# A change to a kernel

A Trainium2 kernel in raw Bass. Each change is traced through the code before it is run; then its result is given, and at the end why.

## The inputs

The reference program's inputs, by name, type and shape:

~~~text
x: float32 [128, 32, 256]
ctx_1024: float32 [128, 257, 256]
L0_xattn_Wq: float32 [256, 256]
L0_xattn_bq: float32 [256]
L0_xattn_Wk: float32 [256, 256]
L0_xattn_bk: float32 [256]
L0_xattn_Wv: float32 [256, 256]
L0_xattn_bv: float32 [256]
L0_xattn_Wo: float32 [256, 256]
L0_xattn_bo: float32 [256]
L0_attn_in_w: float32 [512, 256]
L0_attn_in_b: float32 [512]
L0_attn_conv_w: float32 [512, 1, 3]
L0_attn_conv_b: float32 [512]
L0_attn_x_proj_w: float32 [80, 512]
L0_attn_x_proj_b: float32 [80]
L0_attn_dt_w: float32 [512, 64]
L0_attn_dt_b: float32 [512]
L0_attn_A_log: float32 [512, 16]
L0_attn_D_param: float32 [512]
L0_attn_out_w: float32 [256, 512]
L0_attn_out_b: float32 [256]
L0_ffn_w_gate: float32 [1024, 256]
L0_ffn_w_up: float32 [1024, 256]
L0_ffn_w_down: float32 [256, 1024]
~~~

## The kernel

This version passes the check below. Parts that the changes do not touch are left out, as marked.

~~~python
import concourse.bass as bass
from concourse import mybir
from contextlib import ExitStack
SEQS, LEN, DIM, KEYS = 128, 32, 256, 257
INNER, STATES, RANK, HIDDEN = 512, 16, 64, 1024
P = 128
BLOCKS = 8
TOK = SEQS * LEN // BLOCKS
BSEQ = SEQS // BLOCKS
GROUPS = TOK // P
GSEQ = P // LEN
HALVES = DIM // P
TILES = INNER // P
KT = HIDDEN // P
CPT = 11
SLOTS = TILES * CPT
SIZES = (4,) * 8
COUNT = len(SIZES)
FIRST_GROUP = [sum(SIZES[:b]) for b in range(COUNT + 1)]
BG = 4
EPS = 1e-5
MAGIC = 12582912.0
SCALE = DIM ** -0.5
DROWS = RANK + 1
XROWS = DROWS + STATES
A, B, D, E = range(4)
KEY_ORDER = (("t", 0), ("t", 1), ("n", 0), ("t", 2), ("n", 1), ("t", 3), ("n", 2), ("n", 3))
FIRST_KEYS = ((("t", 0), 0), (("t", 1), 1), (("n", 0), 3), (("t", 2), 2), (("n", 1), 4), (("n", 2), 5),
              (("t", 3), 0), (("n", 3), 1))
def _key_loads():
    loads, last, turn = [], {}, 0
    for b in range(COUNT):
        loads.append([])
        for (kind, g), buffer in FIRST_KEYS if b == 0 else [(k, (turn + i) % 3) for i, k in enumerate(KEY_ORDER)]:
            loads[b].append((kind, g, buffer, last.get(buffer)))
            last[buffer] = (b, kind, g)
        turn += len(KEY_ORDER) if b else 0
    return loads
KEY_LOADS = _key_loads()
KEY_BUFFER = {(b, kind, g): buffer for b in range(COUNT) for kind, g, buffer, _ in KEY_LOADS[b]}
PREP_P = 9
KB_AT = 260
Y_AT = 0
LEAD = {"scalar": 1, "gpsimd": 3, "vector": 0, "tensor": -1}
PREPARE = [
    ("vo_rep", [7]),
    ("vo_evac", [47]),
    ("abs_sum", [51, 51, 52, 53]),
    ("vo", [5]),
    ("mixer_weights", [14]),
    ("quantise", [5, 21, 53, 53]),
    ("qk", [2]),
    ("scales", [57]),
    ("total", [41]),
]
FIRST = [
# ... lines 57 to 97 left out
SECOND = [
# ... lines 99 to 139 left out
PRE = [
# ... lines 141 to 181 left out
PRE_END = [
# ... lines 183 to 214 left out
    ("silu", [61, 67, 67, 67]),
    ("rstd1", [0]),
    ("b_load", [80, 82, 85, 87]),
    ("xn1", [5]),
    ("p_last", [14, 26, 30, 38]),
    ("score", [6, 11, 24, 27]),
    ("times_u", [82, 82, 85, 85]),
    ("rstd2", [52]),
]
POST_FIRST = [
    ("h_evac", [32, 35, 73, 79]),
    ("down", [32, 60, 75, 82]),
    ("y_last", [0]),
    ("x_evac", [13]),
    ("scale_x", [12]),
    ("tanh", [14, 16, 19, 24, 41, 46, 58, 68]),
    ("x_max", [9]),
    ("out_proj", [2, 2]),
    ("x2", [4, 5]),
    ("h_turn", [29, 33, 72, 78]),
    ("scale_h", [21, 33, 69, 75]),
    ("h_max", [19, 31, 54, 71]),
    ("x_turn", [7]),
    ("stats3", [6]),
    ("h_floor", [20, 31, 58, 72]),
    ("gate", [15, 17, 19, 28, 43, 45, 57, 68]),
    ("h_scale", [22, 32, 67, 73]),
    ("hidden", [16, 18, 20, 30, 43, 50, 63, 69]),
    ("up", [10, 14, 17, 23, 37, 44, 51, 65]),
    ("rstd3", [4]),
    ("xn3", [9]),
    ("finish", [31, 63, 77, 86]),
]
POST = [
    ("h_evac", [32, 35, 73, 79]),
    ("down", [32, 60, 75, 82]),
    ("y_last", [0]),
    ("x_evac", [13]),
    ("scale_x", [12]),
    ("tanh", [14, 16, 19, 24, 41, 46, 58, 68]),
    ("x_max", [9]),
    ("out_proj", [2, 2]),
    ("x2", [4, 5]),
    ("h_turn", [29, 33, 72, 78]),
    ("scale_h", [21, 33, 69, 75]),
    ("h_max", [19, 31, 54, 71]),
    ("x_turn", [7]),
    ("stats3", [6]),
    ("h_floor", [20, 31, 58, 72]),
    ("gate", [15, 17, 19, 28, 43, 45, 57, 68]),
    ("h_scale", [22, 32, 67, 73]),
    ("hidden", [16, 18, 20, 30, 43, 50, 63, 69]),
    ("up", [10, 14, 17, 23, 37, 44, 51, 65]),
    ("rstd3", [4]),
    ("xn3", [9]),
    ("finish", [31, 63, 77, 86]),
]
POST_END = [
    ("h_evac", [32, 35, 73, 79]),
    ("down", [32, 60, 75, 82]),
    ("y_last", [0]),
    ("x_evac", [13]),
    ("scale_x", [12]),
    ("tanh", [14, 16, 19, 24, 41, 46, 58, 68]),
    ("x_max", [9]),
    ("gate", [15, 17, 19, 28, 43, 45, 57, 68]),
    ("out_proj", [2, 2]),
    ("x2", [4, 5]),
    ("h_turn", [29, 33, 72, 78]),
    ("scale_h", [21, 33, 69, 75]),
    ("h_max", [19, 31, 54, 71]),
    ("x_turn", [7]),
    ("stats3", [6]),
# ... lines 288 to 295 left out
LAST = [
# ... lines 297 to 319 left out
TAIL = [
    ("out_ahead", [70, 71, 74, 76]),
]
WARM = {
# ... lines 324 to 329 left out
def _scan_slots():
    table = []
    for m in range(TILES):
        pair, single = ((0, 2), (1, 0))[m % 2]
        for i in range(CPT // 2):
            table += [(m, 3 * i, 2, pair), (m, 3 * i + 2, 1, single)]
        table.append((m, STATES - 1, 1, (0, 2)[m % 2]))
    return table
SCAN = _scan_slots()
PAIRED = (2, 4, 6)
PAIR_LAG = 4
SUMS = [[k for k in range(CPT) if k + 2 * (k in PAIRED) == c] for c in range(CPT)]
SUM_SLOTS = [c for c in range(CPT) if SUMS[c]]
def sums_to(g):
    m, c = divmod(g, CPT)
    return m * len(SUM_SLOTS) + SUM_SLOTS.index(c + 2 * (c in PAIRED)) + 1
def pairs_to(g):
    m, c = divmod(g, CPT)
    return m * len(PAIRED) + PAIRED.index(c) + 1
def slots_to(n):
    return next(c + 1 for c in range(CPT) if SCAN[c][1] <= n < SCAN[c][1] + SCAN[c][2])
def _agenda(*tables):
    found = {step: [] for step in range(2 * SLOTS)}
    for stage, parts in tables:
        for step in range(2 * SLOTS):
            for part, at in parts:
                found[step] += [(stage, part, g) for g, when in enumerate(at) if when == step]
    return found
AGENDA = [
# ... lines 359 to 366 left out
def perceiver_layer(nc, t, out):
    f32, bf16 = mybir.dt.float32, mybir.dt.bfloat16
    ALU, ACT, AX = mybir.AluOpType, mybir.ActivationFunctionType, mybir.AxisListType
    ctx = ExitStack()
    with ctx:
        def sb(name, shape, dt=f32):
            return ctx.enter_context(nc.sbuf_tensor(name, shape, dt))
        per_block = {}
        def sem(name, per, groups=0):
            s = ctx.enter_context(nc.semaphore(name))
            per_block[id(s)] = (s, per, groups)
            return s
        def reach(eng, s, block, count):
            _, per, groups = per_block[id(s)]
            value = per * (FIRST_GROUP[block] // groups if groups else block) + count
            if value > 0:
                eng.wait_ge(s, value)
        def after(eng, s, block, count):
            if count > 0:
                reach(eng, s, block, count)
        ident = sb("ident", [P, P])
# ... lines 388 to 396 left out
        up_q = sb("up_q", [P, HALVES, HIDDEN], bf16)
        down_q = sb("down_q", [P, KT, DIM], bf16)
        q_bias = sb("q_bias", [P, HALVES])
        kb_col = sb("kb_col", [P, HALVES])
        kb_const = sb("kb_const", [P, 1])
        vo_row = sb("vo_row", [P, DIM])
        ob_row = sb("ob_row", [P, DIM])
        cols = sb("cols", [P, 10, TILES])
        IN_B, CONV_B, D_SKIP, TAP0, TAP1, TAP2, MID, FIRST, LAST, TAP_B = range(10)
        neg_a = sb("neg_a", [P, TILES, STATES])
        xp_b = sb("xp_b", [XROWS, 1])
        ffn_s = sb("ffn_s", [P, 3])
        eps4 = sb("eps4", [P, GROUPS])
        magic = sb("magic", [P, 1])
        unmagic = sb("unmagic", [P, 1])
        ones = sb("ones", [P, P])
        neg1 = sb("neg1", [P, GROUPS])
        pw = sb("pw", [P, GROUPS])
        x_in = [sb(f"x_in{i}", [P, GROUPS, DIM]) for i in range(4)]
        u = [sb(f"u{i}", [P, TILES, TOK]) for i in range(2)]
        delta = sb("delta", [P, TILES, TOK])
        w = sb("w", [P, TILES, TOK])
        brep = sb("brep", [P, STATES, TOK])
        state = [sb(f"state{c}", [P, SCAN[c][2] * TOK]) for c in range(CPT)]
        keys = [sb(f"keys{i}", [P, GSEQ * HALVES * KEYS]) for i in range(3)] + [
            k[:, :, :].rearrange("p m t -> p (m t)") for k in (u[1], w, delta)]
        def keys_t(b, g):
            return keys[KEY_BUFFER[b, "t", g]][:, :].rearrange("p (s h k) -> p s h k", s=GSEQ, h=HALVES)
        def keys_n(b, g):
            return keys[KEY_BUFFER[b, "n", g]][:, 0:GSEQ * 2 * DIM].rearrange("p (s k d) -> p s k d", s=GSEQ, k=2)
        keys_l = [sb(f"keys_l{i}", [P, DIM]) for i in range(2)]
        xn_t = sb("xn_t", [P, HALVES, TOK])
        soft = sb("soft", [P, TILES, TOK])
        q_t = soft[:, 0:HALVES, :]
        xn = soft[:, HALVES:, :].rearrange("p h t -> p (h t)").rearrange("p (g d) -> p g d", g=GROUPS)
        z_t = xn[:, :, :].rearrange("p g d -> p (g d)").rearrange("p (h t) -> p h t", h=HALVES)
        probs = [sb(f"probs{i}", [P, KEYS]) for i in range(2)]
        p_last = sb("p_last", [P, GSEQ])
        p_t = sb("p_t", [P, 2, P])
        pl_t = sb("pl_t", [P, P])
        z = sb("z", [P, DIM])
        x_dbl = sb("x_dbl", [XROWS, TOK])
        xq_t = sb("xq_t", [P, HALVES, TOK], bf16)
        sg = [sb(f"sg{i}", [P, TOK]) for i in range(2)]
        hid = [sb(f"hid{i}", [P, HIDDEN]) for i in range(2)]
        xn3 = hid[0][:, :].rearrange("p (g d) -> p g d", g=GROUPS)
        hq_t = sb("hq_t", [P, KT, P], bf16)
        raw = [sb(f"raw{k}", [P, GROUPS, 6]) for k in range(3)]
        mv = [sb(f"mv{k}", [P, GROUPS, 2]) for k in range(3)]
        ve = [sb(f"ve{k}", [P, GROUPS]) for k in range(3)]
        rstd = [sb(f"rstd{k}", [P, GROUPS]) for k in range(3)]
        nm = [sb(f"nm{k}", [P, GROUPS]) for k in range(3)]
        nmr = [sb(f"nmr{k}", [P, GROUPS]) for k in range(3)]
        kb = sb("kb", [P, GROUPS])
        mx = sb("mx", [P, GROUPS])
        nmx = sb("nmx", [P, GROUPS])
        ebias = sb("ebias", [P, GROUPS])
        esum = sb("esum", [P, GROUPS])
        rsum = sb("rsum", [P, GROUPS])
        sx = sb("sx", [P, GROUPS])
        ag = sb("ag", [P, GROUPS])
        hs = sb("hs", [P, GROUPS])
        hm = sb("hm", [P, GROUPS])
        hfloor = sb("hfloor", [P, GROUPS])
        ht = sb("ht", [P, GROUPS])
        sh = sb("sh", [P, GROUPS])
        beta = sb("beta", [P, GROUPS])
        wait_v = sb("wait_v", [P, 1])
        acc = ctx.enter_context(nc.psum_tensor("acc", [P, TOK], f32))
        decay = ctx.enter_context(nc.psum_tensor("decay", [P, 3 * BSEQ, LEN], f32))
        bank = ctx.enter_context(nc.psum_tensor("bank", [P, 4, TOK], f32))
        stage = brep[:, :, :].rearrange("p n t -> p (n t)")
        wq_s = stage[:, 0:2 * DIM].rearrange("p (o d) -> p o d", o=2)
        wk_s = stage[:, 512:1024].rearrange("p (o d) -> p o d", o=2)
        wv_s = stage[:, 1024:1536].rearrange("p (o d) -> p o d", o=2)
        bias_s = stage[:, 1536:1542].rearrange("p (o d) -> p o d", o=3)
        bk_rep = stage[:, 1544:1800].rearrange("p (o m) -> p o m", o=2)
        bv_rep = stage[:, 1800:2056].rearrange("p (o m) -> p o m", o=2)
        sums = stage[:, 2184:2187]
# ... lines 476 to 478 left out
        a_loaded = sem("a_loaded", 0)
# ... lines 480 to 519 left out
        ebias_ready = sem("ebias_ready", 1, 1)
        probs_ready = sem("probs_ready", 1, 1)
        rsum_ready = sem("rsum_ready", 1, 1)
        p_last_ready = sem("p_last_ready", 1, 1)
        p_turned = sem("p_turned", 1, 1)
        p_t_ready = sem("p_t_ready", 1, 1)
        z_done = sem("z_done", 1, 1)
        z_ready = sem("z_ready", 1, 1)
        z_turned = sem("z_turned", 1, 1)
        z_t_ready = sem("z_t_ready", 1, 1)
        attn_done = sem("attn_done", 1, 2)
        x1_ready = sem("x1_ready", 1, 2)
        h_done = sem("h_done", TILES)
        h_ready = sem("h_ready", TILES)
        tap0_done = sem("tap0_done", TILES)
        tap2_done = sem("tap2_done", TILES)
        u_ready = sem("u_ready", TILES)
        xp_done = sem("xp_done", 1)
        x_dbl_ready = sem("x_dbl_ready", 1)
        dt_done = sem("dt_done", TILES)
        delta_ready = sem("delta_ready", TILES)
        w_done = sem("w_done", TILES)
        decay_ready = sem("decay_ready", SLOTS)
        input_ready = sem("input_ready", SLOTS)
        scan_done = sem("scan_done", SLOTS)
        paired = sem("paired", TILES * len(PAIRED))
        summed = sem("summed", TILES * len(SUM_SLOTS))
        y_ready = sem("y_ready", TILES)
# ... lines 548 to 569 left out
        block = ctx.enter_context(nc.Block())
        def slots(engine, j, par, pre, scan, post):
            for step in range(2 * SLOTS):
                slot, second = divmod(step, 2)
                at = slot + LEAD[engine]
                if second and at < 0 and post:
                    yield "chunk", j - 2, at + SLOTS, par
                if second and 0 <= at < SLOTS and scan:
                    yield "chunk", j - 1, at, 1 - par
                if second and at >= SLOTS and pre:
                    yield "chunk", j, at - SLOTS, par
                for stage, part, g in AGENDA[j][step]:
                    if stage == "post":
                        yield part, j - 2, g, par
                    elif stage == "tail":
                        yield part, j - 1, g, 1 - par
                    else:
                        yield part, j, g, par
        def ffn_banks(g, scan):
            return (A, B) if scan or g % 2 == 0 else (D, E)
        def att_banks(g, scan):
            return (D, E) if scan or g % 2 == 0 else (A, B)
        def phases(phase, eng):
            for j in range(COUNT + 2):
                phase(j, j % 2, j < COUNT, 1 <= j <= COUNT, j >= 2)
        @block.sync
        def _(sp):
# ... lines 597 to 600 left out
            def load_mixer_weights():
                sp.dma_start(ob_row[:, :], t["out_b"].partition_broadcast(P)).then_inc(w_loaded, 16)
                sp.dma_start(cols[:, 0:MID, :], t["cols"]).then_inc(w_loaded, 16)
                sp.dma_start(neg_a[:, :, :], t["A_log"]).then_inc(w_loaded, 16)
                sp.dma_start(xp_b[:, :], t["x_proj_b"]).then_inc(w_loaded, 16)
                sp.dma_start(in_w[:, :, :], t["in_wT"]).then_inc(w_loaded, 16)
                sp.dma_start(xp_w[:, :, :], t["x_proj_wT"]).then_inc(w_loaded, 16)
                sp.dma_start(dt_w[:, :], t["dt_wT"]).then_inc(w_loaded, 16)
                sp.dma_start(out_w[:, :, :], t["out_wT"]).then_inc(w_loaded, 16)
            def load_ffn_weights():
                sp.dma_start(ffn_f[0], t["w_gateT"]).then_inc(f_loaded[0], 16)
                sp.dma_start(ffn_f[1], t["w_upT"]).then_inc(f_loaded[1], 16)
                sp.dma_start(ffn_f[2], t["w_downT0"]).then_inc(f_loaded[2], 16)
                sp.dma_start(ffn_f[3], t["w_downT1"]).then_inc(f_loaded[3], 16)
            def phase(j, par, pre, scan, post):
                def pairs(b):
                    for i in range(SIZES[b] // 2):
                        at, second = divmod(FIRST_GROUP[b] // 2 + i, 2)
                        yield slice(2 * i, 2 * i + 2), at, slice(2 * second, 2 * second + 2)
# ... lines 620 to 632 left out
                def load_last_row(b, g, loaded):
                    if b == 0 and g < 2:
                        sp.wait_ge(prep_p, PREP_P)
                    else:
                        reach(sp, z_done, *((b, g - 1) if g >= 2 else (b - 1, GROUPS - 1 + g)))
                    sp.dma_start(keys_l[g % 2][0:GSEQ, :], t["keys_l"][FIRST_GROUP[b] + g]).then_inc(loaded, 16)
                if pre:
# ... lines 640 to 659 left out
                    if j:
                        reach(sp, b_loaded[BG - 1], j - 1, 16)
                    sp.dma_start(t["b_scratch"][:, 0:SIZES[j] * P], x_dbl[DROWS:XROWS, 0:SIZES[j] * P]).then_inc(b_stored, 16)
                if post:
                    b = j - 2
# ... lines 665 to 671 left out
        def _(pool):
# ... lines 673 to 681 left out
            pool.wait_ge(prep_p, PREP_P)
            def rsqrt(k, block_):
                n = slice(0, SIZES[block_])
                reach(pool, moments_ready[k], block_, SIZES[block_])
                nc.gpsimd.tensor_tensor(ve[k][:, n], mv[k][:, n, 1], eps4[:, n], ALU.add).then_inc(var_ready[k], 1)
                nc.gpsimd.tensor_tensor(nm[k][:, n], mv[k][:, n, 0], neg1[:, n], ALU.mult).then_inc(nm_ready[k], 1)
                reach(pool, var_ready[k], block_, 1)
                nc.gpsimd.tensor_tensor(rstd[k][:, n], ve[k][:, n], pw[:, n], ALU.pow).then_inc(rstd_ready[k], 1)
                reach(pool, nm_ready[k], block_, 1)
                reach(pool, rstd_ready[k], block_, 1)
                nc.gpsimd.tensor_tensor(nmr[k][:, n], nm[k][:, n], rstd[k][:, n], ALU.mult).then_inc(nmr_ready[k], 1)
            def add_row(k, block_, x, row):
                n = SIZES[block_]
                nc.gpsimd.tensor_tensor(x[:, 0:n, :], x[:, 0:n, :], row[:, :].unsqueeze(1).to_broadcast((P, n, DIM)),
                                        ALU.add).then_inc(res_biased[k], 1)
            def quantise(i):
                to = (gate_q[:, :, :].rearrange("p h n -> p (h n)"), up_q[:, :, :].rearrange("p h n -> p (h n)"),
                      down_q[:, 0:KT // 2, :].rearrange("p k n -> p (k n)"),
                      down_q[:, KT // 2:KT, :].rearrange("p k n -> p (k n)"))[i]
                n = min(i, 2)
                pool.wait_ge(scales_ready, 1)
                nc.gpsimd.tensor_scalar(ffn_f[i], ffn_f[i], inv_s[:, n:n + 1], MAGIC, ALU.mult, ALU.add)\
                    .then_inc(quantising, 1)
                pool.wait_ge(quantising, 2 * i + 1)
                nc.gpsimd.tensor_scalar(ffn_f[i], ffn_f[i], -MAGIC, 1.0, ALU.add, ALU.mult).then_inc(quantising, 1)
                pool.wait_ge(quantising, 2 * i + 2)
                nc.gpsimd.tensor_scalar(to, ffn_f[i], 1.0, -1.0, ALU.min, ALU.max).then_inc(quantised, 1)
            def phase(j, par, pre, scan, post):
                for part, b, g, odd in slots("gpsimd", j, par, pre, scan, post):
                    groups, tok = SIZES[b], SIZES[b] * P
                    if part == "chunk":
# ... lines 713 to 725 left out
                        nc.gpsimd.tensor_tensor(
                            state[g % CPT][:, 0:count * tok].rearrange("p (c t) -> p c t", c=count),
                            w[:, m, 0:tok].unsqueeze(1).to_broadcast((P, count, tok)),
                            brep[:, n:n + count, 0:tok], ALU.mult).then_inc(input_ready, 1)
                        done = g - PAIR_LAG
                        if done >= 0 and done % CPT in PAIRED:
# ... lines 732 to 761 left out
        def _(act):
            act.dma_start(x_in[0][:, :, :], t["x"][0]).then_inc(x_loaded, 16 * (GROUPS // 2))
            act.dma_start(ident[:, :], t["ident"]).then_inc(a_loaded, 16)
            act.dma_start(own_seq[:, :], t["own_seq"]).then_inc(a_loaded, 16)
            act.dma_start(bias_s[:, 2, :], t["bv"]).then_inc(v_loaded, 16)
            act.dma_start(wv_s, t["Wv"]).then_inc(v_loaded, 16)
            act.dma_start(o_w[:, :, :], t["WoT"]).then_inc(v_loaded, 16)
            act.dma_start(vo_row[:, :], t["bo"].partition_broadcast(P)).then_inc(v_loaded, 16)
            act.wait_ge(prep_p, PREP_P)
            nc.scalar.activation(esum[:, 0:1], eps4[:, 0:1], ACT.Exp).then_inc(prep_a, 1)
            def phase(j, par, pre, scan, post):
                def normed(k, block_, x, to):
                    reach(act, nmr_ready[k], block_, 1)
                    for i in range(SIZES[block_]):
                        nc.scalar.activation(to[:, i, :], x[:, i, :], ACT.Identity, bias=nmr[k][:, i:i + 1],
                                             scale=rstd[k][:, i:i + 1]).then_inc(xn_ready[k], 1)
                for part, b, g, odd in slots("scalar", j, par, pre, scan, post):
                    groups, tok = SIZES[b], SIZES[b] * P
                    if part == "chunk":
                        m, n, count, to = SCAN[g]
                        if g % CPT == 0:
                            reach(act, delta_ready, b, m + 1)
                        reach(act, scan_done, b, g - 1)
                        if g < 2:
                            reach(act, zeroed, 0, 1)
                        d = delta[:, m, 0:tok].rearrange("p (q l) -> p q l", l=LEN)[:, :, 1:LEN]
                        for i in range(count):
                            q = to * BSEQ + i * groups * GSEQ
                            last = nc.scalar.activation(decay[:, q:q + groups * GSEQ, 1:LEN], d, ACT.Exp,
                                                        scale=neg_a[:, m, n + i:n + i + 1])
                        last.then_inc(decay_ready, 1)
                    elif part == "mixer_weights":
                        act.wait_ge(w_loaded, 16 * 8)
                        nc.scalar.activation(neg_a[:, :, :], neg_a[:, :, :], ACT.Exp).then_inc(prep_a, 1)
                        act.wait_ge(prep_a, 2)
                        nc.scalar.activation(neg_a[:, :, :], neg_a[:, :, :], ACT.Copy, scale=-1.0).then_inc(prep_a, 1)
                        act.wait_ge(prep_a, 3)
                        act.wait_ge(cols_ready, 1)
                    elif part == "xn3":
                        if b:
                            reach(act, hq_turned, b - 1, 2 * SIZES[b - 1])
                        normed(2, b, x_in[b % 4], xn3)
                    elif part == "scale_x":
                        reach(act, alphas_ready, b, 1)
                        for i in range(groups):
                            nc.scalar.activation(xn3[:, i, :], xn3[:, i, :], ACT.Identity, bias=magic[:, 0:1],
                                                 scale=sx[:, i:i + 1]).then_inc(x_scaled, 1)
                    elif part == "x_evac":
                        for h in range(HALVES):
# ... lines 811 to 813 left out
                    elif part == "tanh":
                        reach(act, gate_done, b, g + 1)
                        after(act, hid_ready, b, g - 1)
                        nc.scalar.activation(sg[g % 2][:, :], bank[:, ffn_banks(g // 2, scan)[0], :], ACT.Tanh,
                                             scale=ag[:, g // 2:g // 2 + 1]).then_inc(gate_tanh, 1)
                    elif part == "scale_h":
                        reach(act, hscale_ready, b, g + 1)
                        nc.scalar.activation(hid[g % 2][:, :], hid[g % 2][:, :], ACT.Identity, bias=magic[:, 0:1],
                                             scale=sh[:, g:g + 1]).then_inc(h_scaled, 1)
                    elif part == "h_evac":
                        after(act, down_done, b, g)
# ... lines 825 to 846 left out
                    elif part == "exp":
                        reach(act, ebias_ready, b, g + 1)
                        after(act, p_turned, b, g - 1)
                        nc.scalar.activation(probs[g % 2][:, :], bank[:, att_banks(g, scan)[0], 0:KEYS], ACT.Exp,
                                             bias=ebias[:, g:g + 1], scale=SCALE,
                                             accum_out=esum[:, g:g + 1]).then_inc(probs_ready, 1)
                    elif part == "p_last":
                        reach(act, probs_ready, b, g + 1)
                        after(act, p_turned, b, g)
                        nc.scalar.activation(p_last[:, :], own_seq[:, :], ACT.Copy,
                                             scale=probs[g % 2][:, KEYS - 1:KEYS]).then_inc(p_last_ready, 1)
                    elif part == "p_evac":
                        reach(act, p_turned, b, g + 1)
# ... lines 860 to 870 left out
                    elif part == "zt_evac":
                        reach(act, z_turned, b, g + 1)
                        nc.scalar.activation(z_t[:, :, g * P:(g + 1) * P],
                                             bank[:, att_banks(g, scan)[1], DIM:2 * DIM].rearrange("p (h t) -> p h t", h=HALVES),
                                             ACT.Copy).then_inc(z_t_ready, 1)
                    elif part == "u_evac":
                        reach(act, h_done, b, g + 1)
                        h = bank[:, (D, E)[g % 2], 0:tok].rearrange("p (q l) -> p q l", l=LEN)
                        to = u[par][:, g, 0:tok].rearrange("p (q l) -> p q l", l=LEN)
                        tap = cols[:, TAP1, g:g + 1]
                        nc.scalar.activation(to[:, :, 1:LEN - 1], h[:, :, 1:LEN - 1], ACT.Identity,
                                             bias=cols[:, TAP_B, g:g + 1], scale=tap)
                        nc.scalar.activation(to[:, :, 0:1], h[:, :, 0:1], ACT.Identity,
                                             bias=cols[:, FIRST, g:g + 1], scale=tap)
                        nc.scalar.activation(to[:, :, LEN - 1:LEN], h[:, :, LEN - 1:LEN], ACT.Identity,
                                             bias=cols[:, LAST, g:g + 1], scale=tap).then_inc(h_ready, 1)
                    elif part == "silu":
                        reach(act, tap2_done, b, g + 1)
                        nc.scalar.activation(u[par][:, g, 0:tok], u[par][:, g, 0:tok], ACT.Silu).then_inc(u_ready, 1)
                    elif part == "x_dbl":
                        reach(act, xp_done, b, 1)
                        reach(act, b_stored, b, 0)
                        nc.scalar.activation(x_dbl[:, 0:tok], bank[0:XROWS, D, 0:tok], ACT.Identity,
                                             bias=xp_b[:, 0:1]).then_inc(x_dbl_ready, 1)
                    elif part == "b_load":
                        n = STATES // BG
                        if b == 0 and g == 0:
                            act.wait_ge(quantised, 4)
                        reach(act, b_stored, b, 16)
                        if b:
                            reach(act, input_ready, b - 1, SLOTS - CPT + slots_to((g + 1) * n - 1))
                        act.dma_start(brep[:, g * n:(g + 1) * n, 0:tok],
                                      t["b_scratch"][g * n:(g + 1) * n, 0:tok].partition_broadcast(P))\
                            .then_inc(b_loaded[g], 16)
                    elif part == "softplus":
# ... lines 906 to 915 left out
        def _(dve):
            link_count = [0]
            def link(ins):
                link_count[0] += 1
                ins.then_inc(prep_v, 1)
                dve.wait_ge(prep_v, link_count[0])
# ... lines 922 to 927 left out
            def qk():
                dve.wait_ge(prep_mm, 1)
                nc.vector.tensor_copy(qk_w[:, :, :].rearrange("p h d -> p (h d)"), bank[:, A, :])
                nc.vector.tensor_copy(q_bias[:, :], acc[:, 0:HALVES])
                nc.vector.tensor_copy(kb_col[:, :], acc[:, 4:4 + HALVES])
                nc.vector.tensor_copy(kb_const[:, :], acc[:, 8:9]).then_inc(w_ready, 1)
                dve.wait_ge(w_ready, 1)
            def vo_rep():
                dve.wait_ge(v_loaded, 16 * 4)
                for i in range(2):
                    nc.vector.tensor_scalar(bv_rep[:, i, :], ones[:, :], bias_s[:, 2, i:i + 1], None, ALU.mult)\
                        .then_inc(reps_ready, 1)
            def vo_evac():
                dve.wait_ge(prep_mm, 2)
                nc.vector.tensor_copy(vo_w[:, :, :].rearrange("p h d -> p (h d)"), bank[:, B, :])
                nc.vector.tensor_tensor(vo_row[:, :], acc[:, 0:DIM], vo_row[:, :], ALU.add).then_inc(w_ready, 1)
            def mixer_weights():
                dve.wait_ge(w_loaded, 16 * 8)
                link(nc.vector.tensor_tensor(cols[:, MID, :], cols[:, TAP1, :], cols[:, IN_B, :], ALU.mult))
                link(nc.vector.tensor_tensor(cols[:, MID, :], cols[:, MID, :], cols[:, CONV_B, :], ALU.add))
                link(nc.vector.tensor_tensor(cols[:, FIRST, :], cols[:, TAP2, :], cols[:, IN_B, :], ALU.mult))
                link(nc.vector.tensor_tensor(cols[:, LAST, :], cols[:, TAP0, :], cols[:, IN_B, :], ALU.mult))
                link(nc.vector.tensor_tensor(cols[:, LAST, :], cols[:, LAST, :], cols[:, MID, :], ALU.add))
                link(nc.vector.tensor_tensor(cols[:, TAP_B, :], cols[:, LAST, :], cols[:, FIRST, :], ALU.add))
                nc.vector.tensor_tensor(cols[:, FIRST, :], cols[:, FIRST, :], cols[:, MID, :], ALU.add)\
                    .then_inc(cols_ready, 1)
                dve.wait_ge(cols_ready, 1)
            def abs_sum(i):
                dve.wait_ge(f_loaded[i], 16)
                to = (sums[:, 0:1], sums[:, 1:2], sums[:, 2:3], inv_s[:, 0:1])[i]
                link(nc.vector.tensor_reduce(to, ffn_f[i], AX.X, ALU.add, apply_absolute_value=True))
                if i == 3:
                    nc.vector.tensor_tensor(sums[:, 2:3], sums[:, 2:3], inv_s[:, 0:1], ALU.add)\
                        .then_inc(total_ready, 1)
            def scales():
                dve.wait_ge(prep_mm, 3)
                link(nc.vector.tensor_scalar(ffn_s[:, :], acc[:, 0:3], 1.0 / (HIDDEN * DIM), 1e-5,
                                             ALU.mult, ALU.max))
                nc.vector.reciprocal(inv_s, ffn_s[:, :]).then_inc(scales_ready, 1)
                dve.wait_ge(scales_ready, 1)
                link(nc.vector.tensor_scalar(ffn_s[:, 0:1], ffn_s[:, 0:1], 0.5, None, ALU.mult))
            def phase(j, par, pre, scan, post):
                def stats(k, block_, x):
                    n = SIZES[block_]
                    for i in range(n):
                        nc.vector.bn_stats(raw[k][:, i, :], x[:, i, :]).then_inc(stats_done[k], 1)
                    reach(dve, stats_done[k], block_, n)
                    nc.vector.memset(wait_v[:, :], 0.0)
                    for i in range(n):
                        nc.vector.bn_aggr(mv[k][:, i, :], raw[k][:, i, :]).then_inc(moments_ready[k], 1)
                def y(block_, odd, m):
                    n = SIZES[block_] * P
                    reach(dve, summed, block_, (m + 1) * len(SUM_SLOTS))
                    nc.vector.scalar_tensor_tensor(u[odd][:, m, 0:n], u[odd][:, m, 0:n], cols[:, D_SKIP, m:m + 1],
                                                   acc[:, 0:n], ALU.mult, ALU.add).then_inc(y_ready, 1)
                for part, b, g, odd in slots("vector", j, par, pre, scan, post):
                    groups, tok = SIZES[b], SIZES[b] * P
                    if part == "chunk":
                        m, n, count, of = SCAN[g]
                        reach(dve, decay_ready, b, g + 1)
                        reach(dve, input_ready, b, g + 1)
                        flat = state[g % CPT][:, 0:count * tok]
                        by = decay[:, of * BSEQ:of * BSEQ + count * groups * GSEQ, :].rearrange("p q l -> p (q l)")
                        nc.vector.tensor_tensor_scan(flat, by, flat, 0.0, ALU.mult, ALU.add).then_inc(scan_done, 1)
                        if g % CPT == Y_AT and m:
                            y(b, odd, m - 1)
                    elif part == "qk":
                        qk()
                    elif part == "vo_rep":
                        vo_rep()
                    elif part == "vo_evac":
                        vo_evac()
                    elif part == "mixer_weights":
                        mixer_weights()
                    elif part == "abs_sum":
                        abs_sum(g)
                    elif part == "scales":
                        scales()
# ... lines 1006 to 1015 left out
                    elif part == "x_max":
# ... lines 1017 to 1021 left out
                        reach(dve, xmax_done, b, 1)
                        nc.vector.tensor_scalar(low, top, 1e-5, 1.0 / 127.0, ALU.max, ALU.mult).then_inc(xclip_done, 1)
                        reach(dve, xclip_done, b, 1)
                        nc.vector.reciprocal(sx[:, n], low).then_inc(alphas_ready, 1)
                        nc.vector.tensor_scalar(ag[:, n], low, ffn_s[:, 0:1], None, ALU.mult)\
                            .then_inc(alphas_ready, 1)
                        nc.vector.tensor_scalar(low, low, ffn_s[:, 1:2], None, ALU.mult)\
                            .then_inc(alphas_ready, 1)
                        reach(dve, alphas_ready, b, 3)
                        nc.vector.tensor_tensor(hs[:, n], low, ag[:, n], ALU.mult).then_inc(alphas_ready, 1)
                        reach(dve, alphas_ready, b, 4)
                        nc.vector.reciprocal(low, hs[:, n]).then_inc(alphas_ready, 1)
                        reach(dve, alphas_ready, b, 5)
                        nc.vector.tensor_scalar(hfloor[:, n], low, 1e-5, None, ALU.mult).then_inc(alphas_ready, 1)
                    elif part == "gate":
                        reach(dve, gate_tanh, b, g + 1)
                        up_a = ffn_banks(g // 2, scan)[0]
                        nc.vector.scalar_tensor_tensor(sg[g % 2][:, :], sg[g % 2][:, :], 1.0, bank[:, up_a, :],
                                                       ALU.add, ALU.mult).then_inc(gated, 1)
                    elif part == "hidden":
                        reach(dve, gated, b, g + 1)
# ... lines 1043 to 1052 left out
                    elif part == "h_floor":
                        reach(dve, hmax_done, b, g + 1)
                        nc.vector.tensor_scalar(ht[:, g:g + 1], hm[:, g:g + 1], hfloor[:, g:g + 1], 1.0 / 127.0,
                                                ALU.max, ALU.mult).then_inc(hclip_done, 1)
                    elif part == "h_scale":
                        reach(dve, hclip_done, b, g + 1)
                        nc.vector.reciprocal(sh[:, g:g + 1], ht[:, g:g + 1]).then_inc(hscale_ready, 1)
                        nc.vector.tensor_scalar(beta[:, g:g + 1], ht[:, g:g + 1], hs[:, g:g + 1], ffn_s[:, 2:3],
                                                ALU.mult, ALU.mult).then_inc(beta_ready, 1)
                    elif part == "finish":
                        reach(dve, down_done, b, g + 1)
                        reach(dve, beta_ready, b, g + 1)
                        r = x_in[b % 4][:, g, :]
                        nc.vector.scalar_tensor_tensor(r, bank[:, ffn_banks(g, scan)[0], 0:DIM], beta[:, g:g + 1],
                                                       r, ALU.mult, ALU.add).then_inc(out_ready, 1)
                    elif part == "y_last":
                        y(b, par, TILES - 1)
                    elif part == "stats1":
                        reach(dve, x_loaded, b, 16 * (groups // 2))
                        stats(0, b, x_in[b % 4])
                    elif part == "stats2":
                        reach(dve, x1_ready, b, groups // 2)
                        stats(1, b, x_in[b % 4])
                    elif part == "s_max":
                        reach(dve, scores_done, b, g + 1)
                        one = slice(g, g + 1)
                        if g == 0:
                            nc.vector.tensor_scalar(kb[:, 0:groups], bank[:, D, KB_AT:KB_AT + groups], kb_const[:, 0:1], None,
                                                    ALU.add).then_inc(kb_ready, 1)
                        nc.vector.tensor_reduce(mx[:, one], bank[:, att_banks(g, scan)[0], 0:KEYS], AX.X, ALU.max)\
                            .then_inc(max_done, 1)
# ... lines 1084 to 1089 left out
                    elif part == "s_bias":
                        one = slice(g, g + 1)
                        reach(dve, nmax_done, b, g + 1)
                        nc.vector.tensor_scalar(ebias[:, one], kb[:, one], SCALE, nmx[:, one],
                                                ALU.mult, ALU.add).then_inc(ebias_ready, 1)
                    elif part == "p_sum":
                        reach(dve, probs_ready, b, g + 1)
                        nc.vector.reciprocal(rsum[:, g:g + 1], esum[:, g:g + 1]).then_inc(rsum_ready, 1)
                    elif part == "x1":
                        reach(dve, attn_done, b, g + 1)
                        if g == 0:
                            reach(dve, res_biased[0], b, 1)
                        r = x_in[b % 4][:, 2 * g:2 * g + 2, :].rearrange("p g d -> p (g d)")
                        nc.vector.tensor_tensor(r, bank[:, (D, E)[g], :], r, ALU.add).then_inc(x1_ready, 1)
                    elif part in ("tap0", "tap2"):
                        h = bank[:, (D, E)[g % 2], 0:tok].rearrange("p (q l) -> p q l", l=LEN)
                        to = u[par][:, g, 0:tok].rearrange("p (q l) -> p q l", l=LEN)
                        if part == "tap0":
                            reach(dve, h_ready, b, g + 1)
                            nc.vector.scalar_tensor_tensor(to[:, :, 1:LEN], h[:, :, 0:LEN - 1], cols[:, TAP0, g:g + 1],
                                                           to[:, :, 1:LEN], ALU.mult, ALU.add).then_inc(tap0_done, 1)
                        else:
                            reach(dve, tap0_done, b, g + 1)
                            nc.vector.scalar_tensor_tensor(to[:, :, 0:LEN - 1], h[:, :, 1:LEN], cols[:, TAP2, g:g + 1],
                                                           to[:, :, 0:LEN - 1], ALU.mult, ALU.add).then_inc(tap2_done, 1)
            phases(phase, dve)
        @block.tensor
        def _(pe):
            def mm(o, l, r, first=True, last=True):
                return nc.tensor.matmul(o, l, r, start=first, stop=last)
            def keep_warm(n):
                for _ in range(n):
                    mm(decay[:, 2 * BSEQ:2 * BSEQ + BSEQ // 2, 1:LEN], ones[:, :],
                       ones[:, 0:LEN - 1].unsqueeze(1).to_broadcast((P, BSEQ // 2, LEN - 1)))
# ... lines 1124 to 1139 left out
            def phase(j, par, pre, scan, post):
                halves = turned = downs = 0
                def out_tile(m, i, odd):
                    return mm(bank[:, (D, E)[i // 2], (i % 2) * DIM:(i % 2 + 1) * DIM],
                              u[odd][:, m, i * P:(i + 1) * P], out_w[:, m, :], m == 0 and i % 2 == 0,
                              m == TILES - 1 and i % 2 == 1)
                def a_free(b):
                    after(pe, gated, b, halves)
                    after(pe, hq_t_ready, b, 2 * turned)
                    after(pe, out_ready, b, downs)
                def b_free(b):
                    after(pe, hid_ready, b, halves)
                    after(pe, hq_t_ready, b, 2 * turned)
                for part, b, g, odd in slots("tensor", j, par, pre, scan, post):
# ... lines 1154 to 1156 left out
                    if part == "chunk":
                        m, c = divmod(g, CPT)
                        if c == 0:
                            reach(pe, y_ready, b, m)
                        for k in SUMS[c]:
                            s = m * CPT + k
                            if k in PAIRED:
                                reach(pe, paired, b, pairs_to(s))
                            else:
                                reach(pe, scan_done, b, s + 1)
                            for i in range(1 if k in PAIRED else SCAN[s][2]):
                                last = mm(acc[:, 0:tok], ident[:, :], state[s % CPT][:, i * tok:(i + 1) * tok],
                                          k == 0 and i == 0, k == CPT - 1)
                        if SUMS[c]:
                            last.then_inc(summed, 1)
                    elif part == "vo":
                        pe.wait_ge(v_loaded, 16 * 4)
                        for h in range(HALVES):
                            for o in range(2):
                                mm(bank[:, B, h * DIM:(h + 1) * DIM], wv_s[:, o, h * P:(h + 1) * P], o_w[:, o, :],
                                   o == 0, o == 1)
                        pe.wait_ge(reps_ready, 4)
                        pe.wait_ge(w_ready, 1)
                        for o in range(2):
                            last = mm(acc[:, 0:DIM], bv_rep[:, o, :], o_w[:, o, :], o == 0, o == 1)
                        last.then_inc(prep_mm, 1)
                    elif part == "total":
                        pe.wait_ge(total_ready, 1)
                        pe.wait_ge(w_ready, 2)
                        mm(acc[:, 0:3], ones[:, :], sums).then_inc(prep_mm, 1)
                    elif part == "out_proj":
                        if g == 0:
# ... lines 1189 to 1263 left out
                    elif part in ("turn1", "turn2"):
                        k = int(part[-1]) - 1
                        reach(pe, xn_ready[k], b, groups)
                        if b == 0:
                            pe.wait_ge(a_loaded, 16 * 2)
                        if k == 0:
                            reach(pe, delta_ready, b, 0)
# ... lines 1271 to 1303 left out
                    elif part == "p_turn":
# ... lines 1305 to 1309 left out
                        for k in range(2):
                            nc.tensor.transpose(bank[:, to, k * P:(k + 1) * P], probs[g % 2][:, k * P:(k + 1) * P],
                                                ident[:, :])
                        nc.tensor.transpose(bank[0:GSEQ, to, 2 * P:3 * P], p_last[:, :], ident[:, :]).then_inc(p_turned, 1)
                    elif part == "attend":
                        reach(pe, p_t_ready, b, g + 1)
# ... lines 1316 to 1358 left out
                    elif part == "dt":
                        reach(pe, x_dbl_ready, b, 1)
                        after(pe, delta_ready, b, g - 1)
                        mm(bank[:, (D, E)[g % 2], 0:tok], dt_w[:, g * P:(g + 1) * P], x_dbl[0:DROWS, 0:tok]).then_inc(dt_done, 1)
            phases(phase, pe)
def _layouts(a):
# ... lines 1365 to 1367 left out
    def rows(m, parts):
        return m.reshape(parts, P, -1).transpose(1, 0, 2)
    def col(v):
        return v.reshape(TILES, P).T
# ... lines 1372 to 1397 left out
def kernel(**inputs):
# ... lines 1399 to 1404 left out
    t = {k: nc.dram_tensor(f"in_{k}", v.shape, mybir.dt.from_np(v.dtype), kind="ExternalInput").ap()
         for k, v in laid.items()}
    t["x1_scratch"] = nc.dram_tensor("x1_scratch", (BLOCKS, P, GROUPS, DIM), f32).ap()
    t["b_scratch"] = nc.dram_tensor("b_scratch", (STATES, TOK), f32).ap()
    out = nc.dram_tensor("out", (BLOCKS, P, GROUPS, DIM), f32, kind="ExternalOutput").ap()
# ... lines 1410 to 1413 left out
~~~

## The check

Each version is built for the chip and then run in the instruction-level simulator with its race detector on. The run must end, and the outputs must be finite and agree with the reference within bounds. A version can fail by a data race, a semaphore race, a deadlock, NaN or inf, wrong values, a read of memory that it has not written, or a refusal by the build. The simulator fills memory that was never written with NaN and refuses most reads of bytes that still belong to an earlier tile.

## Change 1, to the kernel above

~~~diff
--- before.py
+++ after.py
@@ -40,7 +40,7 @@
 KEY_BUFFER = {(b, kind, g): buffer for b in range(COUNT) for kind, g, buffer, _ in KEY_LOADS[b]}
 PREP_P = 9
 KB_AT = 260
-Y_AT = 0
+Y_AT = 2
 LEAD = {"scalar": 1, "gpsimd": 3, "vector": 0, "tensor": -1}
 PREPARE = [
     ("vo_rep", [7]),
@@ -224,7 +224,7 @@
 POST_FIRST = [
     ("h_evac", [32, 35, 73, 79]),
     ("down", [32, 60, 75, 82]),
-    ("y_last", [0]),
+    ("y_last", [2]),
     ("x_evac", [13]),
     ("scale_x", [12]),
     ("tanh", [14, 16, 19, 24, 41, 46, 58, 68]),
@@ -248,7 +248,7 @@
 POST = [
     ("h_evac", [32, 35, 73, 79]),
     ("down", [32, 60, 75, 82]),
-    ("y_last", [0]),
+    ("y_last", [2]),
     ("x_evac", [13]),
     ("scale_x", [12]),
     ("tanh", [14, 16, 19, 24, 41, 46, 58, 68]),
@@ -272,7 +272,7 @@
 POST_END = [
     ("h_evac", [32, 35, 73, 79]),
     ("down", [32, 60, 75, 82]),
-    ("y_last", [0]),
+    ("y_last", [2]),
     ("x_evac", [13]),
     ("scale_x", [12]),
     ("tanh", [14, 16, 19, 24, 41, 46, 58, 68]),
@@ -406,6 +406,7 @@
         neg_a = sb("neg_a", [P, TILES, STATES])
         xp_b = sb("xp_b", [XROWS, 1])
         ffn_s = sb("ffn_s", [P, 3])
+        skip = sb("skip", [P, TILES, P])
         eps4 = sb("eps4", [P, GROUPS])
         magic = sb("magic", [P, 1])
         unmagic = sb("unmagic", [P, 1])
@@ -434,8 +435,8 @@
         p_last = sb("p_last", [P, GSEQ])
         p_t = sb("p_t", [P, 2, P])
         pl_t = sb("pl_t", [P, P])
-        z = sb("z", [P, DIM])
-        x_dbl = sb("x_dbl", [XROWS, TOK])
+        x_dbl = sb("x_dbl", [P, TOK])
+        z = x_dbl[:, 0:DIM]
         xq_t = sb("xq_t", [P, HALVES, TOK], bf16)
         sg = [sb(f"sg{i}", [P, TOK]) for i in range(2)]
         hid = [sb(f"hid{i}", [P, HIDDEN]) for i in range(2)]
@@ -447,20 +448,8 @@
         rstd = [sb(f"rstd{k}", [P, GROUPS]) for k in range(3)]
         nm = [sb(f"nm{k}", [P, GROUPS]) for k in range(3)]
         nmr = [sb(f"nmr{k}", [P, GROUPS]) for k in range(3)]
-        kb = sb("kb", [P, GROUPS])
-        mx = sb("mx", [P, GROUPS])
-        nmx = sb("nmx", [P, GROUPS])
-        ebias = sb("ebias", [P, GROUPS])
-        esum = sb("esum", [P, GROUPS])
-        rsum = sb("rsum", [P, GROUPS])
-        sx = sb("sx", [P, GROUPS])
-        ag = sb("ag", [P, GROUPS])
-        hs = sb("hs", [P, GROUPS])
-        hm = sb("hm", [P, GROUPS])
-        hfloor = sb("hfloor", [P, GROUPS])
-        ht = sb("ht", [P, GROUPS])
-        sh = sb("sh", [P, GROUPS])
-        beta = sb("beta", [P, GROUPS])
+        small = sb("small", [P, 14, GROUPS])
+        kb, mx, nmx, ebias, esum, rsum, sx, ag, hs, hm, hfloor, ht, sh, beta = (small[:, i, :] for i in range(14))
         wait_v = sb("wait_v", [P, 1])
         acc = ctx.enter_context(nc.psum_tensor("acc", [P, TOK], f32))
         decay = ctx.enter_context(nc.psum_tensor("decay", [P, 3 * BSEQ, LEN], f32))
@@ -529,6 +518,7 @@
         z_t_ready = sem("z_t_ready", 1, 1)
         attn_done = sem("attn_done", 1, 2)
         x1_ready = sem("x1_ready", 1, 2)
+        skip_ready = sem("skip_ready", 0, 0)
         h_done = sem("h_done", TILES)
         h_ready = sem("h_ready", TILES)
         tap0_done = sem("tap0_done", TILES)
@@ -775,6 +765,10 @@
                     for i in range(SIZES[block_]):
                         nc.scalar.activation(to[:, i, :], x[:, i, :], ACT.Identity, bias=nmr[k][:, i:i + 1],
                                              scale=rstd[k][:, i:i + 1]).then_inc(xn_ready[k], 1)
+                def y(block_, odd, m):
+                    n = SIZES[block_] * P
+                    reach(act, summed, block_, (m + 1) * len(SUM_SLOTS))
+                    nc.scalar.activation(u[odd][:, m, 0:n], acc[:, 0:n], ACT.Copy).then_inc(y_ready, 1)
                 for part, b, g, odd in slots("scalar", j, par, pre, scan, post):
                     groups, tok = SIZES[b], SIZES[b] * P
                     if part == "chunk":
@@ -790,8 +784,16 @@
                             last = nc.scalar.activation(decay[:, q:q + groups * GSEQ, 1:LEN], d, ACT.Exp,
                                                         scale=neg_a[:, m, n + i:n + i + 1])
                         last.then_inc(decay_ready, 1)
+                        if g % CPT == Y_AT and m:
+                            y(b, odd, m - 1)
+                    elif part == "y_last":
+                        y(b, par, TILES - 1)
                     elif part == "mixer_weights":
                         act.wait_ge(w_loaded, 16 * 8)
+                        act.wait_ge(a_loaded, 16 * 2)
+                        for m in range(TILES):
+                            nc.scalar.activation(skip[:, m, :], ident[:, :], ACT.Copy, scale=cols[:, D_SKIP, m:m + 1])\
+                                .then_inc(skip_ready, 1)
                         nc.scalar.activation(neg_a[:, :, :], neg_a[:, :, :], ACT.Exp).then_inc(prep_a, 1)
                         act.wait_ge(prep_a, 2)
                         nc.scalar.activation(neg_a[:, :, :], neg_a[:, :, :], ACT.Copy, scale=-1.0).then_inc(prep_a, 1)
@@ -890,7 +892,7 @@
                     elif part == "x_dbl":
                         reach(act, xp_done, b, 1)
                         reach(act, b_stored, b, 0)
-                        nc.scalar.activation(x_dbl[:, 0:tok], bank[0:XROWS, D, 0:tok], ACT.Identity,
+                        nc.scalar.activation(x_dbl[0:XROWS, 0:tok], bank[0:XROWS, D, 0:tok], ACT.Identity,
                                              bias=xp_b[:, 0:1]).then_inc(x_dbl_ready, 1)
                     elif part == "b_load":
                         n = STATES // BG
@@ -975,11 +977,6 @@
                     nc.vector.memset(wait_v[:, :], 0.0)
                     for i in range(n):
                         nc.vector.bn_aggr(mv[k][:, i, :], raw[k][:, i, :]).then_inc(moments_ready[k], 1)
-                def y(block_, odd, m):
-                    n = SIZES[block_] * P
-                    reach(dve, summed, block_, (m + 1) * len(SUM_SLOTS))
-                    nc.vector.scalar_tensor_tensor(u[odd][:, m, 0:n], u[odd][:, m, 0:n], cols[:, D_SKIP, m:m + 1],
-                                                   acc[:, 0:n], ALU.mult, ALU.add).then_inc(y_ready, 1)
                 for part, b, g, odd in slots("vector", j, par, pre, scan, post):
                     groups, tok = SIZES[b], SIZES[b] * P
                     if part == "chunk":
@@ -989,8 +986,6 @@
                         flat = state[g % CPT][:, 0:count * tok]
                         by = decay[:, of * BSEQ:of * BSEQ + count * groups * GSEQ, :].rearrange("p q l -> p (q l)")
                         nc.vector.tensor_tensor_scan(flat, by, flat, 0.0, ALU.mult, ALU.add).then_inc(scan_done, 1)
-                        if g % CPT == Y_AT and m:
-                            y(b, odd, m - 1)
                     elif part == "qk":
                         qk()
                     elif part == "vo_rep":
@@ -1065,8 +1060,6 @@
                         r = x_in[b % 4][:, g, :]
                         nc.vector.scalar_tensor_tensor(r, bank[:, ffn_banks(g, scan)[0], 0:DIM], beta[:, g:g + 1],
                                                        r, ALU.mult, ALU.add).then_inc(out_ready, 1)
-                    elif part == "y_last":
-                        y(b, par, TILES - 1)
                     elif part == "stats1":
                         reach(dve, x_loaded, b, 16 * (groups // 2))
                         stats(0, b, x_in[b % 4])
@@ -1167,6 +1160,11 @@
                             for i in range(1 if k in PAIRED else SCAN[s][2]):
                                 last = mm(acc[:, 0:tok], ident[:, :], state[s % CPT][:, i * tok:(i + 1) * tok],
                                           k == 0 and i == 0, k == CPT - 1)
+                            if k == 0:
+                                if b == 0 and m == 0:
+                                    pe.wait_ge(skip_ready, TILES)
+                                reach(pe, u_ready, b, m + 1)
+                                mm(acc[:, 0:tok], skip[:, m, :], u[odd][:, m, 0:tok], False, False)
                         if SUMS[c]:
                             last.then_inc(summed, 1)
                     elif part == "vo":
~~~

### Trace

**Step 1. The hunks in order.**
- `Y_AT` goes from 0 to 2, and `y_last` from step 0 to step 2 in POST_FIRST, POST and POST_END.
- New SBUF `skip`, [128, 4, 128] f32.
- `z` becomes columns 0:256 of `x_dbl`, which grows to 128 partitions.
- Fourteen [P, 4] tensors become slices of `small`.
- New semaphore `skip_ready`.
- ScalarE gains `y`: it copies `acc` to `u`, increments `y_ready`, and is called from the chunk and `y_last` branches.
- ScalarE `mixer_weights` fills `skip`.
- The `x_dbl` write is sliced to 0:XROWS.
- VectorE loses `y` and both callers.
- TensorE adds `skip[:, m, :]` times `u[odd][:, m]` into `acc` after k == 0.

**Step 2. Arithmetic of the skip term.** Formerly u = u·D + acc. `skip` is `ident` scaled per partition by `cols[:, D_SKIP, m:m + 1]`, so it is diagonal, and `skip.T @ u` is D·u row by row. The Trainium skill's PSUM page says the first matmul clears the written bits of the bank and later ones add. SUMS[0] = [0] and SCAN gives slot 0 of each tile count 2: the i = 0 matmul starts, i = 1 adds, and `skip` with `False, False` adds. All three cover columns 0:512. The copied `acc` is the old result, up to rounding.

**Step 3. Who fills `skip` before its first read?** ScalarE waits `w_loaded` 16·8, matching eight DMAs on it, and `a_loaded` 16·2, matching `ident` and `own_seq`. D_SKIP is row 2, inside the loaded `0:MID` (0:6). VectorE's concurrent writes go to rows 6 to 9, so bytes are disjoint. Four increments follow, and `pe.wait_ge(skip_ready, TILES)` asks for 4 before the first skip matmul. The semaphore has one incrementing engine and is never cleared in the printed lines. Closed by that wait.

**Step 4. Does `summed` still cover the skip matmul?** At c = 0, `last` is the i = 1 state matmul, so the increment precedes the skip matmul. With PAIRED 2, 4, 6 the sums fall at c = 0, 1, 3, 4, 5, 6, 7, 8, 9, 10, so SUM_SLOTS has 10 entries. `y` waits 10·(m + 1), whose final increment belongs to k = 10, issued after the skip matmul. The TensorE page says matmuls complete in program order. Therefore `y` neither reads `acc` early nor overwrites `u[odd][:, m]` under the skip read. The skip matmul's read of `u` is behind `reach(pe, u_ready, b, m + 1)`, which follows silu.

**Step 5. `acc` reuse and parity.** Tile m's first matmul waits `reach(pe, y_ready, b, m)`; for m = 0 this is 4·b, all tiles of the previous block. ScalarE issues y for m − 1 at chunk 11m + 2, for m = 1, 2, 3, plus `y_last`: four per block, in order. `odd` from `slots` is the same buffer on both engines, and `y_last` uses `par` for block j − 2, the same parity.

**Step 6. Can ScalarE's new wait close a cycle?** For m = 1, ScalarE (lead 1) reaches chunk 13 at step 25, finishes its decay, then waits for `summed` 10 of this block. TensorE's chunk 10 is at step 23 (lead −1) and needs scans through chunk 10. ScalarE has already issued decays through chunk 13, and that chunk itself waited only for `scan_done` 12 (chunks 0 to 11). Pair 6 is issued by GpSimd at chunk 10. Scan 11 needs no y. Tiles 2 and 3 repeat this at steps 47 and 69 against TensorE steps 45 and 67. Could TensorE be held before its sum by a later ScalarE item? Printed neighbours: tanh 24, 46 and 68 precede the y steps; `up` 23, 44 and 65 wait at most for results at steps 20, 43 and 63; `h_turn` 72 follows `scale_h` 69. No printed cycle. PRE is left out.

**Step 7. `y_last`.** In phase b + 2, TensorE does chunk 43 at step 1, ScalarE `y_last` at step 2, TensorE `out_proj` at step 2 and the next chunk 0 at step 3. ScalarE's chunk 1 at step 1 waits only for the old block's scans (count 0) and for `zeroed`. In LAST, left out, the step may still be 0; there ScalarE would merely wait for TensorE's step 1, which does not need a later ScalarE instruction in printed code.

**Step 8. `z` over `x_dbl`: does z of block b + 1 destroy x_dbl of block b?** Readers of the old contents are the four `dt` matmuls and the b_scratch DMA. The z evacuation is among omitted lines; only ScalarE or VectorE can read PSUM there.
- It must follow `z_done` of b + 1, hence TensorE's earlier `dt` matmuls in its ordered stream.
- For the DMA, ScalarE's `b_load` does `reach(act, b_stored, b, 16)` in phase b, before all its phase b + 1 work. On VectorE, the first scan of b needs `input_ready`, whose brep data follows that load.

In the other direction, `zt_evac` waits `z_turned` on ScalarE before its own `x_dbl` write. Rows 0:81 are fully rewritten per block, so no constant row is lost. Closed for ScalarE by program order and waits; the VectorE variant closes if the evacuation lies after chunk 0, as scores at step 6 onward suggest.

**Step 9. Waits lost with VectorE's `y`.** VectorE no longer waits on `summed`. Its taps on a later `u` follow `h_ready` from ScalarE; `u_evac` follows `h_done` from TensorE, after the `out_proj` reads. GpSimd's read of `w`, made from `u`, precedes scans and thus `summed`. VectorE's setup reads of `acc` precede its first scan, which TensorE waits for. Nothing opens.

**Step 10. Space and legality.** Summing names per partition, with the omitted weights at their used shapes:
- brep, state and keys: 90208; x_in, u, delta, w: 49152.
- Attention buffers, soft and xn_t: 17928.
- x_dbl, xq_t, sg, hid, hq_t: 18432.
- Quantised weights: 12288; rows, ident, ones: 3072.
- Other weights: 17680; small items about 1344; skip 2048.

That is 212152 bytes against about 208 KiB. Rounding tensors to 32 bytes would add about 552, giving 212704, still inside. Dropping `z` (1024) and merging the fourteen is what makes room; the omitted shapes are inferred. Slices of `small` start on 4-byte boundaries. ScalarE may read PSUM and write SBUF, and the skip matmul has [128,128] and [128,512] operands into one bank.

**Step 11. Forecast.** No printed line yields a race or cycle. The riskiest access is the z write over `x_dbl`, closed by `reach(act, b_stored, b, 16)` with TensorE order; next is ScalarE's overwrite of `u`, closed by the full `summed` count. Remaining doubt is the tight space and omitted schedule lines. A pass is expected.

Verdict before the run: it passes the check (chance of passing: 85 in 100).

### Result

The version passed the check.

## Why change 1 passed

A near version deadlocked:

~~~text
DeadlockException: Deadlock detected!
simulate(): machine quiescent with 15 timeline(s) still parked — deadlock:
  Core 0: PE waits for ACT, ACT waits for PE.
  Core 0: PE is stuck at I-7808 (Matmult, kernel.py:1327): z_ready (Sem179) is 11 and must be >= 12. ACT I-2272 (Activation, kernel.py:871) would add 1, but comes 2 instructions after I-2268, where ACT is stuck; 20 more instructions would add to it.
  Core 0: ACT is stuck at I-2268 (Activation, kernel.py:771): summed (Sem199) is 59 and must be >= 60. PE I-7820 (Matmult, kernel.py:1112) would add 1, but comes 8 instr
~~~

From that version to this one:

~~~diff
--- before.py
+++ after.py
@@ -41,5 +41,5 @@
 PREP_P = 9
 KB_AT = 260
-Y_AT = 0
+Y_AT = 2
 LEAD = {"scalar": 1, "gpsimd": 3, "vector": 0, "tensor": -1}
 PREPARE = [
@@ -225,5 +225,5 @@
     ("h_evac", [32, 35, 73, 79]),
     ("down", [32, 60, 75, 82]),
-    ("y_last", [0]),
+    ("y_last", [2]),
     ("x_evac", [13]),
     ("scale_x", [12]),
@@ -249,5 +249,5 @@
     ("h_evac", [32, 35, 73, 79]),
     ("down", [32, 60, 75, 82]),
-    ("y_last", [0]),
+    ("y_last", [2]),
     ("x_evac", [13]),
     ("scale_x", [12]),
@@ -273,5 +273,5 @@
     ("h_evac", [32, 35, 73, 79]),
     ("down", [32, 60, 75, 82]),
-    ("y_last", [0]),
+    ("y_last", [2]),
     ("x_evac", [13]),
     ("scale_x", [12]),
~~~

The easiest place to break is the wait that moved to ScalarE with `y`: `reach(act, summed, block_, (m + 1) * len(SUM_SLOTS))`. Each engine runs its list in order, so TensorE must issue the tile's last sum without needing anything ScalarE lists after `y`. `Y_AT = 2` secures this.

SUM_SLOTS has 10 entries, so `summed` 60 is 40 + 20: tile 1 of block 1. With `Y_AT = 0`, ScalarE calls this `y` at chunk 22. Its lead of 1 puts that in slot 21, step 43. TensorE's chunk 21, with lead -1, is in slot 22, step 45. ScalarE therefore blocks two steps before the sum it needs.

`z_ready` 12 is the fourth group of block 2. The message places its increment (I-2272) on ScalarE after the blocked I-2268. TensorE stops at I-7808, waiting for it, ahead of I-7820, which would bring `summed` to 60. That closes the cycle.

With `Y_AT = 2`, `y` follows chunk 24 at step 47, after the sum at step 45, so the z evacuation comes first. `("y_last", [2])` does the same at the block's end: TensorE's chunk 43 is at step 1. Whether `y_last` at 0 alone would hang is not run. The rule comes from the code and the message.

On a chip. No chip run of this version is shown, and a pass in the simulator leaves that open.

The trace in hindsight. The forecast was right. Step 6 decided it: TensorE's sums at steps 23, 45 and 67 precede the ScalarE waits at 25, 47 and 69, and these recount. It tested only the printed neighbours and said "PRE is left out"; the near version's cycle ran through that part, by `z_ready`. Step 11 then called the z write over `x_dbl` the riskiest access, while the near failure was the wait that step 6 had treated. 

Step 7 guessed about LAST, step 8 about the engine that evacuates z, and step 10 about omitted weight shapes. The message shows ScalarE adding to `z_ready`, which settles step 8's doubt about VectorE. The pass settles that the build has space and that the omitted schedules do not hang in the simulator.

To carry over. When a wait moves to another in-order engine, recompute from the leads and tables the step at which it is issued and the step of the instruction that satisfies it. Check that the producer needs nothing the waiting engine lists later, evacuations for other blocks included.
